# A change to a kernel

A Trainium2 kernel in raw Bass. Each change is traced through the code before it is run; then its result is given, and at the end why.

## The inputs

From the reference program:

~~~python
kernel_name = 'mk_xattn_ffn_d2_seqx_r8_a9e6c0'
~~~

The reference program's inputs, by name, type and shape:

~~~text
x: float32 [32, 128, 128]
ctx_1024: float32 [32, 120, 128]
mask_BxS2_bk0: bool [32, 120]
mask_1x1xSxS2_ik0: int32 [1, 1, 128, 120]
L0_xattn_ln_x_w: float32 [128]
L0_xattn_ln_x_b: float32 [128]
L0_xattn_ln_l_w: float32 [128]
L0_xattn_ln_l_b: float32 [128]
L0_xattn_Wq: float32 [128, 512]
L0_xattn_Wkv: float32 [128, 1024]
L0_xattn_q_scale: float32 [64]
L0_xattn_k_scale: float32 [64]
L0_xattn_Wo: float32 [512, 128]
L0_xattn_ln_o_w: float32 [128]
L0_xattn_ln_o_b: float32 [128]
L0_ffn_Wm: float32 [1536, 128]
L0_ffn_Wp: float32 [128, 1536]
L0_ffn_Wc1: float32 [32, 128]
L0_ffn_Wc2: float32 [1536, 32]
L1_xattn_w_q: float32 [128, 128]
L1_xattn_w_k: float32 [128, 128]
L1_xattn_w_v: float32 [128, 128]
L1_xattn_w_o: float32 [128, 128]
L1_ffn_g1: float32 [128]
L1_ffn_Wq: float32 [128, 128]
L1_ffn_Wdkv: float32 [128, 64]
L1_ffn_Wuk: float32 [64, 128]
L1_ffn_Wuv: float32 [64, 128]
L1_ffn_Wo: float32 [128, 128]
L1_ffn_g2: float32 [128]
L1_ffn_gate_w: float32 [128, 8]
L1_ffn_w1: float32 [8, 128, 256]
L1_ffn_w2: float32 [8, 256, 128]
~~~

## The kernel

This version passes the check below. Parts that the changes do not touch are left out, as marked.

~~~python
from contextlib import ExitStack, contextmanager
import concourse.bass as bass
from concourse import mybir
ALU = mybir.AluOpType
ACT = mybir.ActivationFunctionType
AX = mybir.AxisListType
F32 = mybir.dt.float32
BF16 = mybir.dt.bfloat16
I32 = mybir.dt.int32
U32 = mybir.dt.uint32
U8 = mybir.dt.uint8
P = 128
B = 32
D = 128
# ... lines 15 to 17 left out
LN_EPS = 1e-5
RMS_EPS = 1e-6
LAT = 64
# ... lines 21 to 24 left out
FIRST = 4
def wait(eng, sem, value):
    if isinstance(value, int) and value <= 0:
        return
    eng.wait_ge(sem, value)
# ... lines 30 to 32 left out
    def sem(name):
        given.append(nc.alloc_semaphore(f"{phase}_{name}"))
        return given[-1]
# ... lines 36 to 43 left out
        def sb(name, shape, dt=F32, stack=ctx):
            return stack.enter_context(nc.sbuf_tensor(name, shape, dt))
        X = sb("X", [P, B, D])
        X2 = sb("X2", [P, B, D])
        X3 = sb("X3", [P, B, D])
        stats6 = sb("stats6", [P, B, 6])
        mean = sb("mean", [P, B])
        rstd = sb("rstd", [P, B])
        rms = sb("rms", [P, B])
        mhalf = sb("mhalf", [P, B])
        small = sb("small", [P, 4, B])
        ident = sb("ident", [P, P])
        ident_bf = sb("ident_bf", [P, P], BF16)
        ones = sb("ones", [P, P])
        cols = sb("cols", [P, 8])
        LNX_W, LNX_B, LNL_W, LNL_B, QS, KS, G1, G2 = (cols[:, i:i + 1] for i in range(8))
# ... lines 60 to 71 left out
        psum = ctx.enter_context(nc.psum_tensor("psum", [P, 8, 512], F32))
# ... lines 73 to 96 left out
def inverse_roots(pool, out, of, mhalf, some):
    return pool.tensor_tensor(out[:, some], of[:, some], mhalf[0:of.shape[0], some], ALU.pow)
def softmax_units(nc, st, new_sem, psum, H, K, pt_plan, score, bank4_free, bank5_free, ident, tag):
    def sem(name):
        return [new_sem(f"{name}{u}") for u in range(2)]
    def sb(name, shape, dt=F32):
        return st.enter_context(nc.sbuf_tensor(f"{tag}_{name}", shape, dt))
    HB = H // 2
    n_max = [sb(f"n_max{u}", [P, H]) for u in range(2)]
    sums = [sb(f"sums{u}", [P, H]) for u in range(2)]
    r_sums = [sb(f"r_sums{u}", [P, H]) for u in range(2)]
    probs = [sb(f"probs{u}", [P, H, K]) for u in range(2)]
    probsT = [sb(f"probsT{u}", [P, 2, 4, P]) for u in range(2)]
    scored = sem("scored")
# ... lines 111 to 115 left out
    pt0_copied = sem("pt0_copied")
    pt1_copied = sem("pt1_copied")
    pv_done = sem("pv_done")
# ... lines 119 to 163 left out
def run_entries(eng, body, before_loop=None):
    body(0, 0, first=True)
    if before_loop:
        before_loop()
    with eng.Fori(0, B // 2 - 2) as i:
        body(2 * i + 1, 1)
        body(2 * i + 2, 0)
    body(B - 3, 1)
    body(B - 2, 0, after=False)
    body(B - 1, 1, after=False, next_=False)
def l0_attention(nc, psum, X, stats6, mean, rstd, mhalf, small, ident, ident_bf, ones, cols,
                 later_weights, x_in, cols_in, ctx_in, keep_in, lnow_in, lnob_in, wq_in, wkv_in, wo_in):
    H, HD = 8, 64
    K = C + P
# ... lines 178 to 180 left out
        def sb(name, shape, dt=F32):
            return st.enter_context(nc.sbuf_tensor(name, shape, dt))
        sem = sems.enter_context(signals(nc, "l0"))
# ... lines 184 to 190 left out
        wq = sb("wq", [D, INNER])
        wkv = sb("wkv", [D, 2 * INNER])
        wo = sb("wo", [P, 4, D])
# ... lines 194 to 201 left out
        c_loaded = [sem(f"c_loaded{g}") for g in range(NG)]
# ... lines 203 to 213 left out
        var_ready = sem("var_ready")
        scales_made = sem("scales_made")
# ... lines 216 to 306 left out
        cell = {}
# ... lines 308 to 326 left out
        pt_plan = ([(j, 0, C) for j in range(4)], [(j, C, P) for j in range(4)])
        r_wide = [sb(f"r_wide{u}", [P, 4, HD]) for u in range(2)]
        r_spread = sb("r_spread", [P, 2, P])
        outT = sb("outT", [P, 4, P])
        sum_repeated = [sem(f"sum_repeated{u}") for u in range(2)]
        r_turned = [sem(f"r_turned{u}") for u in range(2)]
        r_copied = [sem(f"r_copied{u}") for u in range(2)]
        out_scaled = [sem(f"out_scaled{u}") for u in range(2)]
        projected = sem("projected")
        projection_taken = sem("projection_taken")
        def bank4_free(pe, n, u):
            wait(pe, r_copied[1 - u], n if u == 0 else n + 1)
        def bank5_free(pe, n, u):
            if u == 0:
                wait(pe, projection_taken, n)
            else:
                wait(pe, out_scaled[0], n + 1)
        t = softmax_units(nc, st, sem, psum, 4, K, pt_plan, score, bank4_free, bank5_free, ident, "l0")
        pv_done, probsT = t["pv_done"], t["probsT"]
        def invert_sums(dve, n, u):
            t["dve_invert"](dve, n, u)
            wait(dve, r_turned[u], n)
            dve.tensor_copy(r_wide[u][:, :, :], t["r_sums"][u][:, :].unsqueeze(2).broadcast_to([P, 4, HD])).then_inc(sum_repeated[u], 1)
        def turn_sums(pe, n, u):
            wait(pe, sum_repeated[u], n + 1)
            wait(pe, t["pt0_copied"][u], n + 1)
            for b in range(2):
                tr = pe.transpose(psum[:, 4, b * P:(b + 1) * P],
                                  r_wide[u][:, 2 * b:2 * b + 2, :].rearrange("p h w -> p (h w)"), ident[:, :])
            tr.then_inc(r_turned[u], 1)
        def copy_sums(act, n, u):
            wait(act, r_turned[u], n + 1)
            wait(act, out_scaled[1 - u], n if u == 0 else n + 1)
            act.copy(r_spread[:, :, :], psum[:, 4, 0:2 * P].rearrange("p (b q) -> p b q", b=2)).then_inc(r_copied[u], 1)
# ... lines 361 to 371 left out
        def scale_out(dve, n, u):
            wait(dve, pv_done[u], n + 1)
            wait(dve, r_copied[u], n + 1)
            if u == 0:
                wait(dve, projected, n)
            dve.tensor_tensor(outT[:, 2 * u:2 * u + 2, :], psum[:, 5, 0:256].rearrange("p (b q) -> p b q", b=2),
                              r_spread[:, :, :], ALU.mult).then_inc(out_scaled[u], 1)
        def project(pe, n):
            wait(pe, out_scaled[1], n + 1)
            for c in range(4):
                mm = pe.matmul(psum[:, 5, 0:D], outT[:, c, :], wo[:, c, :], start=(c == 0), stop=(c == 3))
            mm.then_inc(projected, 1)
# ... lines 384 to 421 left out
                def scores(n, u, par, banks=(0, 1)):
                    cell["par"] = par
                    for bank in banks:
                        t["pe_scores"](pe, n, u, bank)
# ... lines 426 to 646 left out
                    pool.tensor_tensor(xs, xs, y_wb[:, :], ALU.add).then_inc(s["x_added"], 1)
                def body(n, par, first=False, next_=True, after=True):
                    if not first:
                        finish(n - 1)
                        add(n - 1)
                    if after:
                        norm_qk(n + 2)
# ... lines 654 to 665 left out
def l0_ffn(nc, psum, X, X2, XN, stats6, mean, rstd, mhalf, small, ident, ones, weights):
    with ExitStack() as sems, ExitStack() as st:
        def sb(name, shape, dt=F32):
            return st.enter_context(nc.sbuf_tensor(name, shape, dt))
# ... lines 670 to 672 left out
        earlier = sb("earlier", [P, P])
# ... lines 674 to 677 left out
            zn=sb("zn", [P, GB, D]), zT=sb("zT", [D, GB * P]), hT=[sb(f"hT{i}", [P, GB * P]) for i in range(4)],
            yT=sb("yT", [D, GB * P]), pool4=sb("pool4", [D, GB]))
        with signals(nc, "ffn") as sem:
            var_ready, router_consts = sem("var_ready"), sem("router_consts")
# ... lines 682 to 731 left out
def entries(n, count=1):
    return slice(n, n + count) if isinstance(n, int) else bass.ds(n, count)
# ... lines 734 to 743 left out
    zn, zT, hT, yT, pool4 = (bufs[k] for k in ("zn", "zT", "hT", "yT", "pool4"))
    ring = 3
    with ExitStack() as sems, ExitStack() as st:
        sem = sems.enter_context(signals(nc, f"ffn_step{step}"))
# ... lines 748 to 752 left out
        multiplied = [sem(f"multiplied{f}") for f in range(chunks)]
# ... lines 754 to 758 left out
        x_added = sem("ffn_x_added")
        x_stats = sem("ffn_x_stats")
        all_scales = sem("all_scales")
        rstd = scales[0] if scales else None
# ... lines 763 to 880 left out
            def body(g, first=False, final=False):
                for k, f in enumerate(range(1, chunks, 2) if maskT is None else range(chunks)):
                    activate(g, f)
                    if k == 0 and not final:
                        load_in(g + 1)
                if not first:
                    write_out(g - 1)
                pool_out(g)
# ... lines 889 to 897 left out
def wait_apart(eng, sem, value, met):
    eng.wait_ge(met, 1)
    wait(eng, sem, value)
def route(nc, psum, pooledT, wc1, wc2, same_entry, earlier, history, maskT, done, ident, ones, flag, step):
    with ExitStack() as sems, ExitStack() as st:
        def sb(name, shape, dt=F32):
            return st.enter_context(nc.sbuf_tensor(f"{name}_{step}", shape, dt))
        sem = sems.enter_context(signals(nc, f"route{step}"))
# ... lines 906 to 942 left out
        def _(pe):
            with where_not_done(pe, flag):
                pe.matmul(psum[0:32, 0, 0:B], wc1[:, :], pooledT[:, :], start=True, stop=True).then_inc(z_done, 1)
                pe.wait_ge(z_taken, 1)
                for q in range(4):
                    mm = pe.matmul(psum[32 * q:32 * q + 32, 1, 0:Q4], zr[:, :], wc2[:, q * Q4:(q + 1) * Q4], start=True, stop=True)
# ... lines 949 to 971 left out
        def _(dve):
            at = [0]
# ... lines 974 to 977 left out
            with where_not_done(dve, flag):
# ... lines 979 to 981 left out
                dve.tensor_scalar(hit[:, :], logits[:, :], 0.0, None, ALU.is_ge, ALU.add, accum_out=count[:, 0:1]).then_inc(counted, 1)
# ... lines 983 to 1008 left out
                with dve.Fori(0, DIGITS // UNROLL) as i:
# ... lines 1010 to 1014 left out
                at[0] += DIGITS * per_digit
                then(dve.memset(bits[:, 0:1], 1))
                count_trials(at[0], 1, DIGITS)
                at[0] += 3
                then(dve.memset(digit[:, :], 0.0))
                then(dve.tensor_tensor(threshold[:, :], found[:, :].bitcast(F32), sign[:, :], ALU.mult))
                then(dve.tensor_scalar(equal[:, :], logits[:, :], threshold[:, :], None, ALU.is_equal, ALU.add, accum_out=count[:, 1:2]))
                dve.tensor_scalar(hit[:, :], logits[:, :], threshold[:, :], None, ALU.is_gt, ALU.add,
                                  accum_out=count[:, 0:1]).then_inc(counted, 1)
                dve.wait_ge(totalled, DIGITS + 3)
                dve.tensor_scalar(need[:, :], total, -1.0, float(F_ITER), ALU.mult, ALU.add)
                then(dve.tensor_copy(offset[:, :], psum[:, 3, 0:1]))
                then(dve.memset(u[:, :], 1.0))
                then(dve.tensor_tensor_scan(rank[:, :], u[:, :], equal[:, :], offset[:, :], ALU.mult, ALU.add))
                then(dve.scalar_tensor_tensor(equal[:, :], rank[:, :], need[:, :], equal[:, :], ALU.is_le, ALU.mult))
                then(dve.tensor_tensor(chosen[:, :], hit[:, :], equal[:, :], ALU.add))
                then(dve.tensor_tensor(combined[:, :], history[:, :], chosen[:, :], ALU.max))
                then(dve.tensor_tensor(hit[:, :], combined[:, :], history[:, :], ALU.subtract))
                then(dve.tensor_copy(history[:, :], combined[:, :]))
                dve.tensor_scalar(combined[:, :], hit[:, :], 1.0, None, ALU.mult, ALU.add, accum_out=count[:, 0:1]).then_inc(mask_ready, 1)
                dve.wait_ge(mask_turned, 1)
                dve.tensor_copy(maskT[:, :, :], psum[:, 5, 0:3 * P].rearrange("p (j c) -> p j c", j=3))
# ... lines 1037 to 1042 stand in the diff
    H, HD = 16, 8
    K = C if l1 else P
    G1 = cols[:, 6:7]
    with ExitStack() as sems, ExitStack() as st:
        def sb(name, shape, dt=F32):
            return st.enter_context(nc.sbuf_tensor(f"{kind}_{name}", shape, dt))
        sem = sems.enter_context(signals(nc, kind))
        wq, wk, wv, wo = (weights[k] for k in ("wq", "wk", "wv", "wo"))
# ... lines 1051 to 1071 stand in the diff
                    pool.memset(bias[:, :], 0.0).then_inc(made, 1)
                pool.memset(own_rows[:, :], 1.0).then_inc(made, 1)
                n = 1 if l1 else 2
                pool.wait_ge(made, n)
                if not l1:
                    pool.affine_select(out=bias[:, :], in_=bias[:, :], compare_op=ALU.is_ge, fill=-1e9, base=0,
                                       pattern=[[-1, K]], channel_multiplier=1)
                pool.affine_select(out=own_rows[:, :], in_=own_rows[:, :], compare_op=ALU.is_ge, fill=0.0, base=0,
# ... lines 1080 to 1346 stand in the diff
                    for tile, src in moe_weights:
                        sp.dma_start(tile[...], src).then_inc(moe_weights_loaded, 16)
                    sp.wait_ge(moe_weights_loaded, 16 * len(moe_weights))
            else:
# ... lines 1351 to 1357 stand in the diff
                    with sp.Fori(0, B // 2 - 1) as i:
                        load(2 * i + 2, 0)
                        load(2 * i + 3, 1)
def moe(nc, psum, X2, X3, stats6, mean, rms, mhalf, small, ident, cols, weights, out):
    NE, HID, HALVES = 8, 256, 2
    G2 = cols[:, 7:8]
    N = GB * P
    with ExitStack() as sems, ExitStack() as st:
        def sb(name, shape, dt=F32):
            return st.enter_context(nc.sbuf_tensor(name, shape, dt))
        sem = sems.enter_context(signals(nc, "moe"))
        w1, w2, gate = (weights[k] for k in ("w1", "w2", "gate"))
        index = sb("index", [P, NE])
        step, var_ready, iota_made = sem("moments_step"), sem("var_ready"), sem("iota_made")
        index_i = sb("index_i", [P, NE], I32)
        with nc.Block() as block:
            @block.vector
            def _(dve):
                moments(dve, stats6, mean, small, step)
                dve.tensor_tensor(small[:, 0, :], mean[:, :], mean[:, :], ALU.mult).then_inc(var_ready, 1)
                dve.wait_ge(var_ready, 1)
                dve.tensor_tensor(small[:, 1, :], small[:, 0, :], small[:, 3, :], ALU.add).then_inc(var_ready, 1)
                dve.wait_ge(var_ready, 2)
                dve.tensor_scalar(small[:, 2, :], small[:, 1, :], RMS_EPS, None, ALU.add).then_inc(var_ready, 1)
# ... lines 1382 to 1384 left out
            def _(pool):
                pool.iota(index_i[:, :], pattern=[[1, NE]], base=0, channel_multiplier=0).then_inc(iota_made, 1)
                pool.wait_ge(var_ready, 3)
                inverse_roots(pool, rms, small[:, 2, :], mhalf, slice(0, GB))
# ... lines 1389 to 1400 left out
        RING = 4
# ... lines 1402 to 1417 left out
        with nc.Block() as block:
            @block.tensor
            def _(pe):
                def turn_input(g):
                    wait(pe, s["h_made"], g + 1)
                    wait(pe, s["h_copied"], g)
                    for b in range(GB):
                        tr = pe.transpose(psum[:, 0, b * P:(b + 1) * P], hn[:, b, :], ident[:, :])
                    tr.then_inc(s["h_turned"], 1)
                def ask_gate(g, par):
                    wait(pe, s["h_copied"], g + 1)
                    wait(pe, s["logits_copied"], g)
                    for b in range(GB):
                        mm = pe.matmul(psum[:, 1, b * NE:(b + 1) * NE], hT[par][:, b * P:(b + 1) * P], gate[:, :],
# ... lines 1432 to 1439 left out
                def down(g, e):
# ... lines 1441 to 1443 left out
                    for b in range(GB):
                        for half in range(HALVES):
                            i = 2 * e + half
                            mm = pe.matmul(psum[:, 5 + e % 2, b * D:(b + 1) * D], hid[i % RING][:, b * P:(b + 1) * P], w2[:, i, :],
                                           start=(half == 0), stop=(half == HALVES - 1))
                    mm.then_inc(expert[e], 1)
                def body(g, par, final=False):
                    for i in range(NC_):
                        up(g, par, i)
                        if i % 2 == 1 and i >= 3:
                            down(g, (i - 3) // 2)
                        if i == 7 and not final:
                            turn_input(g + 1)
                        if i == 9 and not final:
                            ask_gate(g + 1, 1 - par)
                    down(g, NE - 1)
# ... lines 1460 to 1593 left out
    T = lambda n: f(np.asarray(i[n]).T)
# ... lines 1595 to 1620 left out
~~~

## The check

Each version is built for the chip and then run in the instruction-level simulator with its race detector on. The run must end, and the outputs must be finite and agree with the reference within bounds. A version can fail by a data race, a semaphore race, a deadlock, NaN or inf, wrong values, a read of memory that it has not written, or a refusal by the build. The simulator fills memory that was never written with NaN and refuses most reads of bytes that still belong to an earlier tile.

## Change 1, to the kernel above

~~~diff
--- before.py
+++ after.py
@@ -1037,6 +1037,16 @@
                 then(dve.tensor_scalar(novelty[:, :], psum[:, 6, 0:1], 1.0 / (B * F_ITER), None, ALU.mult))
                 then(dve.tensor_scalar(little[:, :], novelty[:, :], 0.7, None, ALU.is_lt))
                 then(dve.tensor_copy(done[:, :], little[:, :]))
+def run_steps(eng, body):
+    for n in range(-2, 4):
+        body(n, n % 2)
+    with eng.Fori(0, B // 2 - 4) as i:
+        body(2 * i + 4, 0)
+        body(2 * i + 5, 1)
+    for n in range(B - 4, B + 2):
+        body(n, n % 2)
+def there(n):
+    return not isinstance(n, int) or 0 <= n < B
 def attention16(nc, kind, psum, XI, XO, stats6, mean, rstd, mhalf, small, ident, ident_bf, ones, cols,
                 weights, ctxT_in, moe_weights):
     l1 = kind == "l1"
@@ -1051,21 +1061,33 @@
         wdkv = None if l1 else weights["wdkv"]
         bias = sb("bias", [P, K], BF16)
         own_rows = sb("own_rows", [P, H])
+        own_slots = sb("own_slots", [P, 4])
         scale = sb("scale", [P, B])
+        V = [sb(f"V{i}", [P, 4 * (P + HD)]) for i in range(2)]
+        ONE = sb("ONE", [P, 4 * (32 + HD)])
         step = sem("moments_step")
         var_ready = sem("var_ready")
-        all_scales = sem("all_scales")
+        one_zeroed = sem("one_zeroed")
+        rows_made = sem("rows_made")
         made = sem("made")
         with nc.Block() as block:
             @block.vector
             def _(dve):
+                dve.memset(ONE[:, :], 0.0).then_inc(one_zeroed, 1)
                 moments(dve, stats6, mean, small, step)
                 dve.tensor_scalar(small[:, 0, :], small[:, 3, :], LN_EPS, None, ALU.add).then_inc(var_ready, 1)
                 if l1:
                     dve.tensor_scalar(bias[:, :], weights["mask"][:, :], 0.0, -2e9, ALU.is_equal, ALU.mult)
-                    return
-                dve.tensor_scalar(small[:, 1, :], small[:, 3, :], 1.0 + RMS_EPS, RMS_EPS * LN_EPS, ALU.mult,
-                                  ALU.add).then_inc(var_ready, 1)
+                else:
+                    dve.tensor_scalar(small[:, 1, :], small[:, 3, :], 1.0 + RMS_EPS, RMS_EPS * LN_EPS, ALU.mult,
+                                      ALU.add).then_inc(var_ready, 1)
+                dve.wait_ge(one_zeroed, 1)
+                for slot in range(4):
+                    dve.memset(ONE[:, slot * (32 + HD):slot * (32 + HD) + HD], 1.0)
+                for q in range(2):
+                    dve.memset(V[q][:, :], 0.0)
+                dve.wait_ge(rows_made, 1)
+                dve.tensor_reduce(own_slots[:, :], own_rows[:, :].rearrange("p (t s) -> p s t", t=4), AX.X, ALU.add)
             @block.gpsimd
             def _(pool):
                 if not l1:
@@ -1080,267 +1102,331 @@
                                    pattern=[[-HD, H]], channel_multiplier=1).then_inc(made, 1)
                 pool.wait_ge(made, n + 1)
                 pool.affine_select(out=own_rows[:, :], in_=own_rows[:, :], compare_op=ALU.is_ge, fill=0.0, base=HD - 1,
-                                   pattern=[[HD, H]], channel_multiplier=-1)
+                                   pattern=[[HD, H]], channel_multiplier=-1).then_inc(rows_made, 1)
                 pool.wait_ge(var_ready, 1 if l1 else 2)
                 inverse_roots(pool, rstd, small[:, 0, :], mhalf, slice(0, FIRST))
                 if not l1:
                     inverse_roots(pool, scale, small[:, 1, :], mhalf, slice(0, FIRST))
+        centred = sb("centred", [P, D])
         zn = sb("zn16", [P, D])
         zT = sb("zT16", [D, P])
         cT = [sb(f"cT{i}", [D, C]) for i in range(2)]
         latT = sb("latT", [LAT, P])
-        kT = sb("kT", [P, K])
-        QT = [sb(f"QT{i}", [P, P]) for i in range(2)]
-        KX = [sb(f"KX{i}", [P, H, K]) for i in range(2)]
-        V = [sb(f"V{i}", [P, 4 * (P + HD)]) for i in range(2)]
-        names = ("z_made z_turned z_copied q_proj q_copied lat_copied k_proj v_proj k_copied v_copied k_spread x_added x_stats "
-                 "v_zeroed").split()
-        s = {name: sem(name) for name in names}
+        qT = sb("qT", [P, P])
+        kT = [sb(f"kT{i}", [P, K]) for i in range(2)]
+        QX = [sb(f"QX{i}", [P, 4, P]) for i in range(2)]
+        n_max = [sb(f"n_max{i}", [P, H]) for i in range(2)]
+        probs = [sb(f"probs{i}", [P, H, K]) for i in range(2)]
+        probsT = sb("probsT", [P, 4, 4, P])
+        r_sums = sb("r_sums", [P, P])
+        outT = sb("outT", [P, P])
+        x_centred = sem("x_centred")
+        z_made = sem("z_made")
+        z_turned = sem("z_turned")
+        z_copied = sem("z_copied")
+        x_out_made = sem("x_out_made")
+        scales_made = sem("scales_made")
+        q_proj = sem("q_proj")
+        lat_copied = sem("lat_copied")
+        kv_proj = sem("kv_proj")
+        q_copied = sem("q_copied")
+        k_copied = sem("k_copied")
+        v_copied = sem("v_copied")
+        q_spread = sem("q_spread")
+        scored = sem("scored")
+        max_a_taken = sem("max_a_taken")
+        max_b_taken = sem("max_b_taken")
+        b_shifted = sem("b_shifted")
+        a_exp_done = sem("a_exp_done")
+        b_exp_done = sem("b_exp_done")
+        turned = [sem(f"turned{g}") for g in range(4)]
+        copied = [sem(f"copied{g}") for g in range(4)]
+        multiplied = [sem(f"multiplied{g}") for g in range(4)]
+        sums_inverted = sem("sums_inverted")
+        out_scaled = sem("out_scaled")
+        projected = sem("projected")
+        projection_added = sem("projection_added")
+        x_stats = sem("x_stats")
         c_loaded = [sem(f"c_loaded{i}") for i in range(2)]
         moe_weights_loaded = sem("moe_weights_loaded")
-        cell = {}
-        def score(pe, n, u, c):
-            par = cell["par"]
-            wait(pe, s["q_copied"], n + 1)
-            wait(pe, s["k_spread"], n + 1)
-            pe.matmul(psum[:, 2 * u + c, 0:4 * K], ident_bf[:, :], bias[:, :].unsqueeze(1).broadcast_to([P, 4, K]),
-                      start=True, stop=False, skip_group_check=True)
-            h = 8 * u + 4 * c
-            return pe.matmul(psum[:, 2 * u + c, 0:4 * K], QT[par][:, :], KX[par][:, h:h + 4, :].rearrange("p h k -> p (h k)"),
-                             start=False, stop=True, skip_group_check=True)
-        pt_plan = ([(j, 0, K) for j in range(4)], [(4 + j, 0, K) for j in range(4)])
-        r_wide = sb("r_wide", [P, 4, 4, HD])
-        r_spread = sb("r_spread", [P, P])
-        first_half = sb("first_half", [P, P])
-        both_halves = sb("both_halves", [P, P])
-        outT = sb("outT", [P, P])
-        sum_repeated = [sem(f"sum_repeated{u}") for u in range(2)]
-        r_turned = sem("r_turned")
-        r_copied = sem("r_copied")
-        half_taken = sem("half_taken")
-        halves_added = sem("halves_added")
-        out_scaled = sem("out_scaled")
-        projected = sem("projected")
-        projection_taken = sem("projection_taken")
-        def bank4_free(pe, n, u):
-            if u == 0:
-                wait(pe, r_copied, n)
-            else:
-                wait(pe, t["pt0_copied"][0], n + 1)
-        def bank5_free(pe, n, u):
-            if u == 0:
-                wait(pe, projection_taken, n)
-            else:
-                wait(pe, half_taken, n + 1)
-        t = softmax_units(nc, st, sem, psum, 8, K, pt_plan, score, bank4_free, bank5_free, ident, kind)
-        pv_done, probsT = t["pv_done"], t["probsT"]
-        def invert_sums(dve, n, u):
-            t["dve_invert"](dve, n, u)
-            wait(dve, r_turned, n)
-            by_tile = t["r_sums"][u][:, :].rearrange("p (s t) -> p t s", t=4).unsqueeze(3).broadcast_to([P, 4, 2, HD])
-            dve.tensor_copy(r_wide[:, :, 2 * u:2 * u + 2, :], by_tile).then_inc(sum_repeated[u], 1)
-        def turn_sums(pe, n):
-            for u in range(2):
-                wait(pe, sum_repeated[u], n + 1)
-            wait(pe, t["pt0_copied"][1], n + 1)
-            pe.transpose(psum[:, 4, 0:P], r_wide[:, :, :, :].rearrange("p t s d -> p (t s d)"), ident[:, :]).then_inc(r_turned, 1)
-        def copy_sums(dve, n):
-            wait(dve, r_turned, n + 1)
-            wait(dve, out_scaled, n)
-            dve.tensor_copy(r_spread[:, :], psum[:, 4, 0:P]).then_inc(r_copied, 1)
-        def multiply_v(pe, n, u, par):
-            wait(pe, t["pt0_copied"][u], n + 1)
-            wait(pe, t["pt1_copied"][u], n + 1)
-            for slot in (2 * u, 2 * u + 1):
-                for tile in range(4):
-                    mm = pe.matmul(psum[32 * tile:32 * tile + 32, 5, 0:P], V[par][0:K, slot * P + 32 * tile:slot * P + 32 * tile + 32],
-                                   probsT[u][0:K, slot - 2 * u, tile, :], start=(slot == 2 * u), stop=(slot == 2 * u + 1),
-                                   skip_group_check=True)
-            mm.then_inc(pv_done[u], 1)
-        def take_first_half(dve, n):
-            wait(dve, pv_done[0], n + 1)
-            wait(dve, halves_added, n)
-            dve.tensor_copy(first_half[:, :], psum[:, 5, 0:P]).then_inc(half_taken, 1)
-        def scale_out(dve, n):
-            wait(dve, pv_done[1], n + 1)
-            wait(dve, half_taken, n + 1)
-            wait(dve, out_scaled, n)
-            dve.tensor_tensor(both_halves[:, :], psum[:, 5, 0:P], first_half[:, :], ALU.add).then_inc(halves_added, 1)
-            wait(dve, halves_added, n + 1)
-            wait(dve, r_copied, n + 1)
-            wait(dve, projected, n)
-            dve.tensor_tensor(outT[:, :], both_halves[:, :], r_spread[:, :], ALU.mult).then_inc(out_scaled, 1)
-        def project(pe, n):
-            wait(pe, out_scaled, n + 1)
-            pe.matmul(psum[:, 5, 0:D], outT[:, :], wo[:, :], start=True, stop=True).then_inc(projected, 1)
+        def row(T, n):
+            return T[:, entries(n), :].rearrange("p a d -> p (a d)")
+        def copy_input(eng, m):
+            if there(m):
+                wait(eng, z_turned, m + 1)
+                wait(eng, q_proj, m)
+                if l1:
+                    eng.tensor_copy(zT[:, :], psum[:, 7, 0:P]).then_inc(z_copied, 1)
+                else:
+                    eng.activation(zT[:, :], psum[:, 7, 0:P], ACT.Copy, scale=G1).then_inc(z_copied, 1)
+        def copy_group(copy, eng, n, g):
+            if there(n):
+                wait(eng, turned[g], n + 1)
+                wait(eng, multiplied[g], n)
+                copy(probsT[0:K, g, :, :], psum[0:K, 4 + g % 2, :].rearrange("k (j q) -> k j q", j=4)).then_inc(copied[g], 1)
+        def copy_values(copy, eng, m, par):
+            if there(m):
+                wait(eng, k_copied, m + 1)
+                wait(eng, multiplied[3], m - 1)
+                placed = V[par][0:K, :].rearrange("k (s c) -> k s c", s=4)[:, :, 0:P].rearrange("k s (t w) -> k s t w", w=32)
+                copy(placed[:, :, :, 0:HD],
+                     psum[0:K, 7, 3 * P:4 * P].rearrange("k (s t d) -> k s t d", s=4, d=HD)).then_inc(v_copied, 1)
         with nc.Block() as block:
             @block.tensor
             def _(pe):
                 def turn_input(m):
-                    wait(pe, s["z_made"], m + 1)
-                    wait(pe, s["k_copied"], m)
-                    pe.transpose(psum[:, 6, 0:P], zn[:, :], ident[:, :]).then_inc(s["z_turned"], 1)
+                    if there(m):
+                        wait(pe, z_made, m + 1)
+                        wait(pe, q_copied, m)
+                        wait(pe, k_copied, m)
+                        wait(pe, v_copied, m)
+                        pe.transpose(psum[:, 7, 0:P], zn[:, :], ident[:, :]).then_inc(z_turned, 1)
                 def project_q(m):
-                    wait(pe, s["z_copied"], m + 1)
-                    wait(pe, s["v_copied"], m)
-                    if not l1:
-                        pe.matmul(psum[0:LAT, 7, P:2 * P], wdkv[:, :], zT[:, :], start=True, stop=True)
-                    pe.matmul(psum[:, 7, 0:P], wq[:, :], zT[:, :], start=True, stop=True).then_inc(s["q_proj"], 1)
-                def project_k(m, par):
-                    if l1:
-                        wait(pe, c_loaded[par], m // 2 * 16 + 16)
-                        pe.matmul(psum[:, 6, 0:K], wk[:, :], cT[par][:, :], start=True, stop=True).then_inc(s["k_proj"], 1)
-                    else:
-                        wait(pe, s["lat_copied"], m + 1)
-                        pe.matmul(psum[:, 6, 0:K], wk[:, :], latT[:, :], start=True, stop=True).then_inc(s["k_proj"], 1)
-                def values(m, par):
-                    wait(pe, s["q_copied"], m + 1)
-                    pe.matmul(psum[0:K, 7, 0:P], cT[par][:, :] if l1 else latT[:, :], wv[:, :], start=True,
-                              stop=True).then_inc(s["v_proj"], 1)
-                def scores(n, u, par, banks=(0, 1)):
-                    cell["par"] = par
-                    for bank in banks:
-                        t["pe_scores"](pe, n, u, bank)
-                def body(n, par, first=False, next_=True, after=True):
-                    if after:
-                        turn_input(n + 2)
-                    if next_:
-                        values(n + 1, 1 - par)
-                    t["pe_turn_probs0"](pe, n, 0)
-                    if not first:
-                        project(pe, n - 1)
-                    if next_:
-                        scores(n + 1, 0, 1 - par, (0,))
-                    t["pe_turn_probs1"](pe, n, 0)
-                    if next_:
-                        scores(n + 1, 0, 1 - par, (1,))
-                    if after:
-                        project_q(n + 2)
-                    multiply_v(pe, n, 0, par)
-                    t["pe_turn_probs0"](pe, n, 1)
-                    if after:
-                        project_k(n + 2, par)
-                    if next_:
-                        scores(n + 1, 1, 1 - par, (0,))
-                    t["pe_turn_probs1"](pe, n, 1)
-                    if next_:
-                        scores(n + 1, 1, 1 - par, (1,))
-                    turn_sums(pe, n)
-                    multiply_v(pe, n, 1, par)
-                def prepare(m):
-                    turn_input(m)
-                    project_q(m)
-                    project_k(m, m)
-                prepare(0)
-                values(0, 0)
-                scores(0, 0, 0)
-                scores(0, 1, 0)
-                prepare(1)
-                wait(pe, s["k_copied"], 2)
-                run_entries(pe, body)
-                project(pe, B - 1)
+                    if there(m):
+                        wait(pe, z_copied, m + 1)
+                        if not l1:
+                            pe.matmul(psum[0:LAT, 7, 2 * P:3 * P], wdkv[:, :], zT[:, :], start=True, stop=True)
+                        pe.matmul(psum[:, 7, P:2 * P], wq[:, :], zT[:, :], start=True, stop=True).then_inc(q_proj, 1)
+                def project_kv(m, par):
+                    if there(m):
+                        if l1:
+                            wait(pe, c_loaded[par], (m - par) * 8 + 16)
+                            source = cT[par]
+                        else:
+                            wait(pe, lat_copied, m + 1)
+                            wait(pe, q_copied, m + 1)
+                            source = latT
+                        at = 2 * P if l1 else 0
+                        pe.matmul(psum[:, 7, at:at + K], wk[:, :], source[:, :], start=True, stop=True)
+                        pe.matmul(psum[0:K, 7, 3 * P:4 * P], source[:, :], wv[:, :], start=True, stop=True).then_inc(kv_proj, 1)
+                def scores(n, par):
+                    if there(n):
+                        wait(pe, q_spread, n + 1)
+                        wait(pe, k_copied, n + 1)
+                        wait(pe, a_exp_done, n)
+                        wait(pe, b_shifted, n)
+                        for t in range(4):
+                            pe.matmul(psum[:, t, 0:4 * K], ident_bf[:, :], bias[:, :].unsqueeze(1).broadcast_to([P, 4, K]),
+                                      start=True, stop=False, skip_group_check=True)
+                        for s in range(4):
+                            for t in range(4):
+                                mm = pe.matmul(psum[:, t, s * K:(s + 1) * K], QX[par][32 * t:32 * t + 32, s, :],
+                                               kT[par][32 * t:32 * t + 32, :], start=False, stop=(s == 3),
+                                               skip_group_check=True)
+                        mm.then_inc(scored, 1)
+                def turn_group(n, par, g):
+                    if there(n):
+                        wait(pe, a_exp_done if g < 2 else b_exp_done, n + 1)
+                        wait(pe, copied[(g + 2) % 4], n if g < 2 else n + 1)
+                        for j in range(4):
+                            tr = pe.transpose(psum[0:K, 4 + g % 2, j * P:(j + 1) * P], probs[par][:, 4 * g + j, :], ident[:, :])
+                        tr.then_inc(turned[g], 1)
+                def multiply_v(n, par, g):
+                    if there(n):
+                        wait(pe, copied[g], n + 1)
+                        if g == 0:
+                            wait(pe, v_copied, n + 1)
+                            wait(pe, projection_added, n)
+                        for tile in range(4):
+                            pe.matmul(psum[32 * tile:32 * tile + 32, 6, 0:P], V[par][0:K, g * P + 32 * tile:g * P + 32 * tile + 32],
+                                      probsT[0:K, g, tile, :], start=(g == 0), stop=(g == 3), skip_group_check=True)
+                        for tile in range(4):
+                            mm = pe.matmul(psum[32 * tile:32 * tile + 32, 6, P:2 * P], ONE[0:K, 32 * g:32 * g + 32],
+                                           probsT[0:K, g, tile, :], start=False, stop=(g == 3), skip_group_check=True)
+                        mm.then_inc(multiplied[g], 1)
+                def project(n):
+                    if there(n):
+                        wait(pe, out_scaled, n + 1)
+                        pe.matmul(psum[:, 6, 2 * P:3 * P], outT[:, :], wo[:, :], start=True, stop=True).then_inc(projected, 1)
+                def body_l1(n, par):
+                    multiply_v(n - 1, 1 - par, 0)
+                    multiply_v(n - 1, 1 - par, 1)
+                    turn_input(n + 1)
+                    project_q(n + 1)
+                    project_kv(n + 1, 1 - par)
+                    multiply_v(n - 1, 1 - par, 2)
+                    multiply_v(n - 1, 1 - par, 3)
+                    turn_group(n, par, 0)
+                    turn_group(n, par, 1)
+                    project(n - 1)
+                    scores(n + 1, 1 - par)
+                    turn_group(n, par, 2)
+                    turn_group(n, par, 3)
+                def body_mla(n, par):
+                    turn_input(n + 1)
+                    turn_group(n - 1, 1 - par, 3)
+                    turn_group(n - 1, 1 - par, 2)
+                    project_q(n + 1)
+                    for g in range(4):
+                        multiply_v(n - 1, 1 - par, g)
+                    turn_group(n, par, 0)
+                    project_kv(n + 1, 1 - par)
+                    turn_group(n, par, 1)
+                    scores(n + 1, 1 - par)
+                    project(n - 1)
+                run_steps(pe, body_l1 if l1 else body_mla)
             @block.scalar
             def _(act):
-                def copy_input(m):
-                    wait(act, s["z_turned"], m + 1)
-                    wait(act, s["q_proj"], m)
-                    act.activation(zT[:, :], psum[:, 6, 0:P], ACT.Copy, scale=1.0 if l1 else G1).then_inc(s["z_copied"], 1)
-                def copy_q(m, par):
-                    wait(act, s["q_proj"], m + 1)
-                    if not l1:
-                        wait(act, s["v_proj"], m)
-                        act.copy(latT[:, :], psum[0:LAT, 7, P:2 * P]).then_inc(s["lat_copied"], 1)
-                    wait(act, t["scored"][1], m - 1)
-                    act.mul(QT[par][:, :], psum[:, 7, 0:P], float(HD) ** -0.5).then_inc(s["q_copied"], 1)
-                def copy_k(m):
-                    wait(act, s["k_proj"], m + 1)
-                    wait(act, s["k_spread"], m)
-                    act.copy(kT[:, :], psum[:, 6, 0:K]).then_inc(s["k_copied"], 1)
-                def copy_values(m, par):
-                    wait(act, s["v_proj"], m + 1)
-                    wait(act, t["pv_done"][1], m - 1)
-                    placed = V[par][0:K, :].rearrange("k (s c) -> k s c", s=4)[:, :, 0:P].rearrange("k s (t w) -> k s t w", w=32)
-                    act.copy(placed[:, :, :, 0:HD], psum[0:K, 7, 0:P].rearrange("k (s t d) -> k s t d", s=4, d=HD)).then_inc(s["v_copied"], 1)
-                def body(n, par, first=False, next_=True, after=True):
-                    if after:
-                        copy_input(n + 2)
-                    if next_:
-                        copy_values(n + 1, 1 - par)
-                    t["act_copy_pt0"](act, n, 0)
-                    t["act_exp"](act, n, 1)
-                    if after:
-                        copy_q(n + 2, par)
-                    if after:
-                        copy_k(n + 2)
-                    t["act_copy_pt0"](act, n, 1)
-                    if next_:
-                        t["act_exp"](act, n + 1, 0)
-                def prepare(m):
-                    copy_input(m)
-                    copy_q(m, m)
-                    copy_k(m)
-                wait(act, s["v_zeroed"], 2)
-                prepare(0)
-                copy_values(0, 0)
-                t["act_exp"](act, 0, 0)
-                prepare(1)
-                run_entries(act, body)
+                def copy_q(m):
+                    if there(m):
+                        wait(act, kv_proj if l1 else q_proj, m + 1)
+                        wait(act, q_spread, m)
+                        act.mul(qT[:, :], psum[:, 7, P:2 * P], float(HD) ** -0.5).then_inc(q_copied, 1)
+                def copy_latent(m):
+                    if there(m):
+                        wait(act, q_proj, m + 1)
+                        wait(act, kv_proj, m)
+                        act.copy(latT[:, :], psum[0:LAT, 7, 2 * P:3 * P]).then_inc(lat_copied, 1)
+                def copy_k(m, par):
+                    if there(m):
+                        wait(act, kv_proj, m + 1)
+                        wait(act, scored, m - 1)
+                        at = 2 * P if l1 else 0
+                        act.copy(kT[par][:, :], psum[:, 7, at:at + K]).then_inc(k_copied, 1)
+                def exp_a(n, par):
+                    if there(n):
+                        wait(act, max_a_taken, n + 1)
+                        wait(act, turned[1], n - 1)
+                        for h in range(8):
+                            e = act.activation(probs[par][:, h, :], psum[:, h // 4, (h % 4) * K:(h % 4 + 1) * K], ACT.Exp,
+                                               bias=n_max[par][:, h:h + 1])
+                        e.then_inc(a_exp_done, 1)
+                def exp_b(n, par):
+                    if there(n):
+                        wait(act, b_shifted, n + 1)
+                        act.activation(probs[par][:, 8:16, :], probs[par][:, 8:16, :], ACT.Exp).then_inc(b_exp_done, 1)
+                def body_l1(n, par):
+                    exp_a(n, par)
+                    copy_q(n + 1)
+                    copy_k(n + 1, 1 - par)
+                    exp_b(n, par)
+                    copy_group(act.copy, act, n, 0)
+                    copy_group(act.copy, act, n, 3)
+                def body_mla(n, par):
+                    copy_values(act.copy, act, n, par)
+                    exp_b(n - 1, 1 - par)
+                    copy_input(act, n + 1)
+                    exp_a(n, par)
+                    copy_q(n + 1)
+                    copy_latent(n + 1)
+                    copy_k(n + 1, 1 - par)
+                    copy_group(act.copy, act, n, 0)
+                run_steps(act, body_l1 if l1 else body_mla)
             @block.vector
             def _(dve):
-                def norm_input(m):
-                    src = XI[:, entries(m), :].rearrange("p a d -> p (a d)")
-                    wait(dve, s["z_turned"], m)
-                    dve.tensor_scalar(zn[:, :], src, mean[:, entries(m)], (rstd if l1 else scale)[:, entries(m)], ALU.subtract,
-                                      ALU.mult).then_inc(s["z_made"], 1)
-                    if not l1:
-                        dve.tensor_scalar(XO[:, entries(m), :].rearrange("p a d -> p (a d)"), src, mean[:, entries(m)],
-                                          rstd[:, entries(m)], ALU.subtract, ALU.mult)
+                def max_a(n, par):
+                    if there(n):
+                        wait(dve, scored, n + 1)
+                        dve.tensor_reduce(n_max[par][:, 0:8].rearrange("p (c j) -> p c j", c=2),
+                                          psum[:, 0:2, 0:4 * K].rearrange("p c (j k) -> p c j k", k=K), AX.X, ALU.max,
+                                          negate=True).then_inc(max_a_taken, 1)
+                def max_b(n, par):
+                    if there(n):
+                        wait(dve, scored, n + 1)
+                        dve.tensor_reduce(n_max[par][:, 8:16].rearrange("p (c j) -> p c j", c=2),
+                                          psum[:, 2:4, 0:4 * K].rearrange("p c (j k) -> p c j k", k=K), AX.X, ALU.max,
+                                          negate=True).then_inc(max_b_taken, 1)
+                def shift_b(n, par):
+                    if there(n):
+                        wait(dve, max_b_taken, n + 1)
+                        wait(dve, turned[3], n - 1)
+                        wait(dve, turned[2], n - 1)
+                        dve.tensor_tensor(probs[par][:, 8:16, :].rearrange("p (c j) k -> p c j k", c=2),
+                                          psum[:, 2:4, 0:4 * K].rearrange("p c (j k) -> p c j k", k=K),
+                                          n_max[par][:, 8:16].rearrange("p (c j) -> p c j", c=2).unsqueeze(3).broadcast_to([P, 2, 4, K]),
+                                          ALU.add).then_inc(b_shifted, 1)
+                def invert_sums(n):
+                    if there(n):
+                        wait(dve, multiplied[3], n + 1)
+                        wait(dve, out_scaled, n)
+                        dve.reciprocal(r_sums[:, :], psum[:, 6, P:2 * P]).then_inc(sums_inverted, 1)
+                def scale_out(n):
+                    if there(n):
+                        wait(dve, sums_inverted, n + 1)
+                        wait(dve, projected, n)
+                        dve.tensor_tensor(outT[:, :], psum[:, 6, 0:P], r_sums[:, :], ALU.mult).then_inc(out_scaled, 1)
                 def add_projection(n):
-                    wait(dve, projected, n + 1)
-                    xs = XO[:, entries(n), :].rearrange("p a d -> p (a d)")
-                    dve.tensor_tensor(xs, psum[:, 5, 0:D], xs, ALU.add).then_inc(projection_taken, 1)
-                    wait_apart(dve, projection_taken, n + 1, s["z_made"])
-                    dve.bn_stats(stats6[:, entries(n), :].rearrange("p a d -> p (a d)"), xs).then_inc(s["x_stats"], 1)
-                def body(n, par, first=False, next_=True, after=True):
-                    if after:
-                        norm_input(n + 2)
-                    if not first:
-                        copy_sums(dve, n - 1)
-                        scale_out(dve, n - 1)
-                    t["dve_max"](dve, n, 1)
-                    if not first:
-                        add_projection(n - 1)
-                    invert_sums(dve, n, 0)
-                    t["dve_copy_pt1"](dve, n, 0)
-                    take_first_half(dve, n)
-                    if next_:
-                        t["dve_max"](dve, n + 1, 0)
-                    invert_sums(dve, n, 1)
-                    t["dve_copy_pt1"](dve, n, 1)
-                for q in range(2):
-                    dve.memset(V[q][:, :], 0.0).then_inc(s["v_zeroed"], 1)
-                norm_input(0)
-                t["dve_max"](dve, 0, 0)
-                norm_input(1)
-                run_entries(dve, body, before_loop=lambda: wait(dve, all_scales, 1 if l1 else 2))
-                copy_sums(dve, B - 1)
-                scale_out(dve, B - 1)
-                add_projection(B - 1)
+                    if there(n):
+                        wait(dve, projected, n + 1)
+                        if not l1:
+                            wait(dve, x_out_made, n + 1)
+                        dve.tensor_tensor(row(XO, n), psum[:, 6, 2 * P:3 * P], row(XO, n), ALU.add).then_inc(projection_added, 1)
+                def take_stats(n):
+                    if there(n):
+                        wait(dve, projection_added, n + 1)
+                        dve.bn_stats(row(stats6, n), row(XO, n)).then_inc(x_stats, 1)
+                def body_l1(n, par):
+                    copy_input(dve, n + 1)
+                    copy_group(dve.tensor_copy, dve, n - 1, 2)
+                    shift_b(n, par)
+                    invert_sums(n - 1)
+                    scale_out(n - 1)
+                    copy_group(dve.tensor_copy, dve, n, 1)
+                    add_projection(n - 1)
+                    take_stats(n - 2)
+                    copy_values(dve.tensor_copy, dve, n + 1, 1 - par)
+                    max_a(n + 1, 1 - par)
+                    max_b(n + 1, 1 - par)
+                def body_mla(n, par):
+                    max_a(n, par)
+                    add_projection(n - 2)
+                    copy_group(dve.tensor_copy, dve, n - 1, 3)
+                    copy_group(dve.tensor_copy, dve, n - 1, 2)
+                    max_b(n, par)
+                    shift_b(n, par)
+                    invert_sums(n - 1)
+                    scale_out(n - 1)
+                    copy_group(dve.tensor_copy, dve, n, 1)
+                    take_stats(n - 2)
+                run_steps(dve, body_l1 if l1 else body_mla)
+                dve.wait_ge(x_stats, B)
             @block.gpsimd
             def _(pool):
-                def spread_k(m, par):
-                    wait(pool, s["k_copied"], m + 1)
-                    wait(pool, t["scored"][1], m - 1)
-                    pool.tensor_tensor(KX[par][:, :, :], kT[:, :].unsqueeze(1).broadcast_to([P, H, K]),
-                                       own_rows[:, :].unsqueeze(2).broadcast_to([P, H, K]), ALU.mult).then_inc(s["k_spread"], 1)
-                spread_k(0, 0)
-                if not l1:
-                    inverse_roots(pool, scale, small[:, 1, :], mhalf, slice(FIRST, B)).then_inc(all_scales, 1)
-                spread_k(1, 1)
-                inverse_roots(pool, rstd, small[:, 0, :], mhalf, slice(FIRST, B)).then_inc(all_scales, 1)
-                with pool.Fori(0, B // 2 - 1) as i:
-                    spread_k(2 * i + 2, 0)
-                    spread_k(2 * i + 3, 1)
+                def centre(m):
+                    if there(m):
+                        pool.tensor_tensor(centred[:, :], row(XI, m), mean[:, entries(m)].broadcast_to([P, D]),
+                                           ALU.subtract).then_inc(x_centred, 1)
+                def norm_input(m):
+                    if there(m):
+                        wait(pool, x_centred, m + 1)
+                        wait(pool, z_turned, m)
+                        pool.tensor_tensor(zn[:, :], centred[:, :], (rstd if l1 else scale)[:, entries(m)].broadcast_to([P, D]),
+                                           ALU.mult).then_inc(z_made, 1)
+                def norm_output(m):
+                    if there(m):
+                        pool.tensor_tensor(row(XO, m), centred[:, :], rstd[:, entries(m)].broadcast_to([P, D]),
+                                           ALU.mult).then_inc(x_out_made, 1)
+                def wait_centred_free(m):
+                    if there(m):
+                        wait(pool, z_made if l1 else x_out_made, m + 1)
+                def spread_q(m, par):
+                    if there(m):
+                        wait(pool, q_copied, m + 1)
+                        wait(pool, scored, m - 1)
+                        pool.tensor_tensor(QX[par][:, :, :], qT[:, :].unsqueeze(1).broadcast_to([P, 4, P]),
+                                           own_slots[:, :].unsqueeze(2).broadcast_to([P, 4, P]), ALU.mult).then_inc(q_spread, 1)
+                def later_scales(n):
+                    if isinstance(n, int) and n < 2:
+                        some = slice(FIRST + 7 * (n + 2), FIRST + 7 * (n + 3))
+                        inverse_roots(pool, rstd, small[:, 0, :], mhalf, some).then_inc(scales_made, 1)
+                        if not l1:
+                            inverse_roots(pool, scale, small[:, 1, :], mhalf, some).then_inc(scales_made, 1)
+                    if isinstance(n, int) and n == 2:
+                        pool.wait_ge(scales_made, 4 if l1 else 8)
+                def body_l1(n, par):
+                    norm_input(n + 1)
+                    wait_centred_free(n + 1)
+                    centre(n + 2)
+                    spread_q(n + 1, 1 - par)
+                    later_scales(n)
+                def body_mla(n, par):
+                    norm_output(n + 1)
+                    spread_q(n + 1, 1 - par)
+                    wait_centred_free(n + 1)
+                    centre(n + 2)
+                    norm_input(n + 2)
+                    later_scales(n)
+                run_steps(pool, body_l1 if l1 else body_mla)
             if not l1:
                 @block.sync
                 def _(sp):
@@ -1351,7 +1437,7 @@
                 @block.sync
                 def _(sp):
                     def load(m, par):
-                        wait(sp, s["v_proj"], m - 1)
+                        wait(sp, kv_proj, m - 1)
                         sp.dma_start(cT[par][:, :], ctxT_in[entries(m)].rearrange("a d t -> (a d) t")).then_inc(c_loaded[par], 16)
                     load(0, 0)
                     load(1, 1)
~~~

### Trace

1. Diff, in order.
   - `run_steps` and `there` are new: n = -2..3, a loop, then B-4..B+1.
   - First block: new `own_slots`, `ONE` and `V` are filled. `one_zeroed` and `rows_made` replace `all_scales`.
   - Buffers: `centred`, `qT`, `kT[2]`, `QX[2]`, `n_max`, `probs`, `probsT`, `r_sums`, `outT`, and about forty semaphores.
   - PE: scores into banks 0-3, transposes into 4-5, values, sums and projection in 6, input, q, latent, k and v in 7.
   - ACT and DVE get the new copies, exponentials, maxima and statistics. Pool gets `centre`, the norms, `spread_q` and `later_scales`.
   - SP: `load` waits on `kv_proj`.

2. `run_steps` with B = 32: -2..3, then twelve trips giving 4..27, then 28..33. Every n occurs once, and `there` drops entries outside 0..31. Last uses: `project(31)` at n = 32; `take_stats(31)` at n = 33; MLA `add_projection(31)` at n = 33. Nothing is lost at either end.

3. Are all constants written before use? `ONE` is zeroed in full, `one_zeroed` is awaited, and ones go to columns 40s..40s+7. Window 32g..32g+31 then has ones at offset 8g. `V` has slot stride 136, so window 128g+32t holds its values at offset 8g. The nearest foreign data start at offset 8g+40 or end before 0, outside the window. `own_slots` waits for `rows_made`. Pool increments that before its `var_ready` wait, so the first block has no cycle.

4. Does the head order agree? `own_slots[p,s]` sums `own_rows` over t, so it is 1 where (p//8)%4 == s. Score bank t, slot s therefore covers rows 32t+8s, which is head 4t+s, and `probs` index h uses bank h//4, slot h%4. Group g turns heads 4g+j. V's `(s t d)` puts head 4g+j at output rows 32j+8g, the same rows as the removed code. The sums from `ONE` land on those rows, so the mapping closes.

5. PSUM flags in banks 0-3. The bias matmul has `start=True` over 0:4K on 128 partitions; the QX matmuls then add with `start=False`. The Trainium skill's PSUM page says a matmul without first_mm adds where the bit is set, so the bias stays. Row tile t writes only bank t, so no two row tiles share a bank.

6. Bank 6. For g = 0 each tile's `start=True` clears its own 32-partition quadrant; the `ONE` matmuls at P:2P use `start=False`. The PSUM page says the cleared region is the bank on the written quadrants, so the first `ONE` write overwrites and later ones add. `project` starts afresh only after `out_scaled`, when values and sums have been read. The next g = 0 waits `projection_added, n`. DVE alone reads this bank, so PE and DVE alternate.

7. Can bank 7 be touched by two engines at once? `turn_input(m)` waits for `q_copied`, `k_copied` and `v_copied` at m, covering all readers of entry m-1. `project_q` waits `z_copied`. In L1, `project_kv` follows `project_q`, and `copy_q` waits on `kv_proj`, so ACT reads after both. DVE's `copy_values` waits `k_copied, m + 1`, behind ACT's `copy_q` and `copy_k`. In MLA, `project_kv` waits `lat_copied` and `q_copied`, and the later readers are all ACT. Closed.

8. Banks 4-5: g=0 waits `copied[2]` at n, g=1 `copied[3]` at n, g=2 `copied[0]` at n+1, g=3 `copied[1]` at n+1. Each is the preceding tenant of its bank, also with MLA's order 3, 2. For banks 0-3, `scores(n)` waits `a_exp_done` and `b_shifted` at n. `exp_a` follows `max_a_taken`, while DVE's B half uses other banks.

9. Reused SBUF. `QX[par]` and `kT[par]` wait `scored, m-1`; `V[par]` waits `multiplied[3], m-1`; `probs` waits on `turned` at n-1; `probsT[g]` on `multiplied[g], n`; `qT` on `q_spread, m`; `zT` on `q_proj, m`; `latT` on `kv_proj, m`; `zn` on `z_turned, m`; `r_sums` and `outT` on `out_scaled` and `projected`. Each value covers the last reader two entries back for paired buffers, one back for single ones.

10. Is `centred` overwritten too early in MLA? `wait_centred_free` waits only `x_out_made`, while `norm_input(n+1)` read `centred` too. `spread_q(n+1)` before it waits `q_copied` at n+2, which follows copy, projection, `z_copied` and the PE turn that waited `z_made` at n+2. That read has finished.

11. Scales: Pool fills 4..10, 11..17, 18..24 and 25..31 at n = -2..1 and waits at n = 2. MLA calls `norm_input(n + 2)` before `later_scales(n)`, so at n = 2 it reads `scale[:, 4]` ahead of that wait. Is that unordered? The column was made at n = -2. At n = 0, `spread_q(1)` waits `q_copied` 2, which needs `z_made` 2 from `norm_input(1)`, issued on Pool after that write. The GPSIMD page says each core begins an instruction after finishing its share of the one before, and completion needs all eight cores. So a later instruction's completion covers it.

12. Semaphore counts: each counter has one incrementing engine per kind. For `c_loaded`, m = 5, par = 1 waits 4*8+16 = 48, the third load of that parity. `load(m)` waits `kv_proj` m-1, the end of entry m-2's reads, so two loads of one buffer never overlap.

13. Deadlock, L1, body n. PE needs `copied[0]` and `copied[1]` of n-1 from the previous bodies. `turn_input(n+1)` needs values copied by DVE at body n-1. DVE starts with `copy_input(n+1)`, feeding `project_q`, with `project_kv` behind it on PE. ACT's `copy_q` and `copy_k` follow, then Pool's spread and `scores(n+1)`. DVE's `shift_b(n)` precedes its sums and feeds `exp_b`. DVE's maxima of n+1 come last. No wait points forward.

14. Deadlock, MLA, body n. `copy_values(n)` is first on ACT and releases `turn_input(n+1)`. `exp_b(n-1)` uses the previous body's shift, then groups 3 and 2 turn. DVE `max_a(n)` uses the previous body's scores; `add_projection(n-2)` uses the projection ending the previous PE body. Turning group 0 needs `exp_a(n)`; `project_kv` needs the latent copied after it; `scores(n+1)` needs `shift_b(n)`. `project(n-1)` comes last. All are satisfiable.

15. Legality: Pool touches only SBUF; `shift_b`, `scale_out` and `add_projection` take one PSUM input each; PSUM writes come from PE at fp32; row and column tiles start at 0/32/64/96. The removed `KX`, `r_wide` and the second softmax set offset the new buffers; a full sum cannot be formed.

16. Forecast: no fault follows from the printed lines. The riskiest new access is Pool's `scale[:, 4]` read at n = 2, closed by the `q_copied` wait in `spread_q` at n = 0. A small residue remains for a race there or a builder refusal.

Verdict before the run: it passes the check (chance of passing: 77 in 100).

### Result

The version passed the check. It also gave the right result on a Trainium2 chip.

## Why change 1 passed

A near version failed with a data race:

~~~text
PsumBankConflict: PSUM bank conflict (core 0): Activation READ(psum) and the earlier PE WRITE(psum) both use PSUM bank 7, partitions 0-31, and nothing orders them: the earlier instruction is PE instruction #2432 and engine Activation is only synchronized with PE instructions through #2430.
Prior Instruction I-4254 :  PE Matmult out=[dt.float32@psum_set+3968:[[4096, 120], [1, 128]]] in=[dt.float32@l1_wv_set:[[128, 128], [1, 128]], dt.float32@l1_cT0_set:[[120, 128], [1, 120]]] start_tensor_calc=True stop_tensor_calc=True tile_size=(128, 128) tile_position=(0, 0)  update:S[l1_kv_proj]++1
[cut]
~~~

From that version to this one (the hunks that bear on the fault; 5 others are left out):

~~~diff
--- before.py
+++ after.py
@@ -1165,5 +1167,5 @@
         def copy_values(copy, eng, m, par):
             if there(m):
-                wait(eng, kv_proj, m + 1)
+                wait(eng, k_copied, m + 1)
                 wait(eng, multiplied[3], m - 1)
                 placed = V[par][0:K, :].rearrange("k (s c) -> k s c", s=4)[:, :, 0:P].rearrange("k s (t w) -> k s t w", w=32)
@@ -1268,5 +1270,5 @@
                 def copy_q(m):
                     if there(m):
-                        wait(act, q_proj, m + 1)
+                        wait(act, kv_proj if l1 else q_proj, m + 1)
                         wait(act, q_spread, m)
                         act.mul(qT[:, :], psum[:, 7, P:2 * P], float(HD) ** -0.5).then_inc(q_copied, 1)
~~~

The tightest place is PSUM bank 7 in the `l1` attention. PE writes q at `P:2 * P`, then runs k and v without waiting for ACT to copy q, because only the MLA branch of `project_kv` has `wait(pe, q_copied, m + 1)`. What keeps ACT out is `wait(act, kv_proj if l1 else q_proj, m + 1)` in `copy_q`. `kv_proj` is raised by the v matmul, the last write to the bank for that entry. The next write, `turn_input`, waits for `q_copied`, `k_copied` and `v_copied`.

The near version had `wait(act, q_proj, m + 1)`. Its message names the prior write as PE #2432, the matmul of `l1_wv_set` that updates `l1_kv_proj`; its offset 3968 is 7 * 512 + 384, bank 7 at `3 * P`. ACT was ordered only through #2430, likely the q matmul. The ACT instruction is cut off but is likely `copy_q`: in `l1`, `copy_k` waits for `kv_proj` and `copy_input` runs on DVE.

The rule comes from the message and the Trainium skill's PSUM page: two engines may not touch one bank and quadrant at once, even at different columns. The same page counts two reads too, so `wait(eng, k_copied, m + 1)` keeps DVE's `copy_values` behind ACT's reads; the near version lacked that wait as well, but its printed message names only the ACT and PE pair.

The trace in hindsight. The forecast was right. Step 7 decided it: "In L1, `project_kv` follows `project_q`, and `copy_q` waits on `kv_proj`, so ACT reads after both." Step 16 ranked another access as riskiest, the `scale[:, 4]` read; the near run broke at bank 7.

Step 3 is false in "The nearest foreign data start at offset 8g+40": that holds for `ONE` and for V's tile 3 (g below 3), but for V's tiles 0 to 2 the next tile starts at 8g+32, still outside the 32-wide window.

The pass settles the check's doubts about the order in steps 10 and 11 and the unformed space sum in step 15. The chip run gave the right result, but does not prove the Pool inference of step 11 in general.

To carry over. When several results for different engines share one PSUM bank and quadrant, check that each reader waits for the last matmul there before its next reuse and that PE waits for that reader before that reuse, as `turn_input` does with `q_copied`, `k_copied` and `v_copied`, or that PE waits for that reader before its very next matmul there, as `project_q` does with `z_copied`. A wait for the matmul that made the reader's own columns is not enough alone, and readers on two engines that share a quadrant of the bank must be ordered too.
